# A change to a kernel

A Trainium2 kernel in raw Bass. Each change is traced through the code before it is run; then its result is given, and at the end why.

## The inputs

The reference program's inputs, by name, type and shape:

~~~text
x: float32 [8, 512, 256]
ctx_1024: float32 [8, 512, 256]
mask_Bx1xSxS2_ik1: int32 [8, 1, 512, 512]
L0_attn_ln_w: float32 [256]
L0_attn_ln_b: float32 [256]
L0_attn_in_proj_w: float32 [1288, 256]
L0_attn_conv_w: float32 [768, 4]
L0_attn_conv_b: float32 [768]
L0_attn_dt_bias: float32 [8]
L0_attn_A_log: float32 [8]
L0_attn_D: float32 [8]
L0_attn_norm_w: float32 [512]
L0_attn_out_proj_w: float32 [256, 512]
L0_xattn_adj: float32 [512, 512]
L0_xattn_Wq: float32 [256, 256]
L0_xattn_bq: float32 [256]
L0_xattn_Wk: float32 [256, 256]
L0_xattn_bk: float32 [256]
L0_xattn_Wv: float32 [256, 256]
L0_xattn_bv: float32 [256]
L0_xattn_Wo: float32 [256, 256]
L0_xattn_bo: float32 [256]
L0_ffn_tile_sigs: float32 [8, 32]
L0_ffn_W: float32 [8, 256, 256]
L0_ffn_b: float32 [8, 256]
~~~

## The kernel

This version passes the check below. Parts that the changes do not touch are left out, as marked.

~~~python
from contextlib import ExitStack
import numpy as np
import concourse.bass as bass
from concourse import mybir
F32 = mybir.dt.float32
F32R = mybir.dt.float32r
I32 = mybir.dt.int32
U32 = mybir.dt.uint32
ALU = mybir.AluOpType
ACT = mybir.ActivationFunctionType
AX = mybir.AxisListType
P = 128
B, S, E = 8, 512, 256
C = S // P
KE = E // P
DI, DS, NH, HD, DC = 512, 128, 8, 64, 4
KI = DI // P
CT = (DI + 2 * DS) // P
AH, AD = 16, 16
# ... lines 20 to 23 left out
UNITS = C * AH
GROUPS = C * G
HP = AH // 2
PRE = 3
RING = 4
# ... lines 29 to 32 left out
NT = 8
PD = 32
EPS = 1e-5
MASKED = -1e30
SEG = 32
# ... lines 38 to 49 stand in the diff
STAGES = {
    ("ln1",): {"dve": -1130, "pool": -1180}, ("ln2",): {"dve": -1070}, ("ln2r",): {"dve": -725, "pool": -695, "sp": -325},
    ("lnT",): {"pe": -1000, "act": -990}, ("dt1",): {"pe": -965, "act": -950, "dve": -935}, ("dtT",): {"pe": -950, "act": -965}, ("bc", 4): {"pe": -915, "act": -915},
    ("conv", 4): {"pool": -840}, ("bc", 5): {"pe": -865, "act": -855}, ("conv", 5): {"dve": -840}, ("bc", 0): {"pe": -830, "act": -840},
# ... lines 54 to 89 left out
FIRST = {
# ... lines 91 to 124 left out
    ("inter", 3): {"pe": -125, "dve": -88}, ("sdec", 3): {"pool": 420}, ("intra", 3): {"pe": -85, "dve": -36}, ("state", 3): {"pe": 450, "dve": 650},
    ("gate", 3): {"act": 152, "dve": -15}, ("gate2", 3): {"dve": 190, "pool": 250}, ("o", 3): {"pe": -70, "act": -36},
    ("x1", 3): {"pe": 200, "dve": 270, "pool": 404}, ("xq", 3): {"dve": 280, "pool": 740}, ("q1", 3): {"pe": 405, "act": 382},
    ("q2", 3): {"pe": 540, "act": 517}, ("qsplit", 3): {"dve": 835, "sp": 667}, ("qin", 3): {"sp": 915}, ("cwb",): {"dve": -1800},
# ... lines 129 to 136 stand in the diff
        todo = []
        for b in range(B):
            for stage, where in STAGES.items():
# ... lines 140 to 152 left out
S_BANKS = 3
# ... lines 154 to 164 left out
def build(nc, t):
    ctx = ExitStack()
    with ctx:
        def sb(name, shape, dt=F32):
            return ctx.enter_context(nc.sbuf_tensor(name, shape, dt))
        def sem(name):
# ... lines 171 to 184 stand in the diff
        lnw, lnb = sb("lnw", [P, KE]), sb("lnb", [P, KE])
        cw, cb = sb("cw", [P, CT, DC]), sb("cb", [P, CT])
        dtb, nega = sb("dtb", [P, C, NH]), sb("nega", [P, NH])
# ... lines 188 to 195 left out
        st, mv, ve, rs = sb("st", [P, C, 6]), sb("mv", [P, C, 2]), sb("ve", [P, C, 2]), sb("rs", [P, C, 2])
        xnr = sb("xnr", [P, 2, C, E])
# ... lines 198 to 207 stand in the diff
        L = sb("L", [P, NH, P])
# ... lines 209 to 215 stand in the diff
        tap = ygT
        state = sb("state", [P, NH, HD])
        sdec = state
        ss, se, rr = sb("ss", [P, 1]), sb("se", [P, 1]), sb("rr", [P, 1])
        st2, mv2, ve2, r2 = sb("st2", [P, 6]), sb("mv2", [P, 2]), sb("ve2", [P, 1]), sb("r2", [P, 1])
        kf = zt
        kp = sb("kp", [P, 2, KE, S], F32R)
        xqT, qf = sb("xqT", [P, KE, P]), sb("qf", [P, KE, P])
        qp = sb("qp", [P, 2, KE, P], F32R)
        vas = [sb(f"va_{i}", [P, C, AH, VW]) for i in range(2)]
        ams = [sb(f"am_{i}", [P, C, S]) for i in range(2)]
        q_st = sb("q_st", [P, 2, AH, P], F32R)
        k_st = sb("k_st", [P, HP, S], F32R)
        T = sb("T", [P, RING, S])
# ... lines 230 to 234 left out
        OnT = sb("OnT", [P, KE, P])
        row_of, expert_of = sb("row_of", [P, BLOCKS], I32), sb("expert_of", [P, BLOCKS], I32)
# ... lines 237 to 250 stand in the diff
        ps = [ctx.enter_context(nc.psum_tensor(f"ps{i}", [P, 512], F32)) for i in range(S_BANKS)]
        pt = [ctx.enter_context(nc.psum_tensor(f"pt{i}", [P, 512], F32)) for i in range(2)]
        po = ctx.enter_context(nc.psum_tensor("po", [P, 512], F32))
        ident_in, ln_in, w_in, consts, kv_in, more_consts = (sem(n) for n in ("ident_in", "ln_in", "w_in", "consts", "kv_in", "more_consts"))
        m_full = [sem(f"m_full{k}") for k in range(M_BANKS)]
        m_read = [sem(f"m_read{k}") for k in range(M_BANKS)]
        setup = {n: sem(f"setup_{n}") for n in ("act", "dve", "pool", "scaled", "pad", "zeros", "sums")}
        PER = dict(
            x_loaded=16, ctx_loaded=16, mask_loaded0=16, mask_loaded1=16, stats=C, mean_var=C, var_eps=2, rstd=1, normed=C, ln_x=C, residual=1,
            conv_pool=0, tap_product=0, conv_dve=0, tanh=CT, silu=CT, z_tanh=C, dt_step=12, dt_exp=1, dt_series=2, dt_ready=4, gram_masked=C, decay_mask=2 * C, L=2 * C,
# ... lines 261 to 264 left out
            pv=GROUPS, sums_out=C, sums_turned=C, recip=C, heads_normed=C,
            x2_out0=16 * 2, x2_out1=16 * 2)
        sems = {n: sem(n) for n in PER}
        def at(name, b, k):
            return max(b * PER[name] + k, 0)
# ... lines 270 to 273 left out
        def full(name, b):
            return m_full[tile(name, b) % M_BANKS]
        def read(name, b):
            return m_read[tile(name, b) % M_BANKS]
        def latest(names, b):
            return max((n for n in names if (n, b) in M_TILES), key=lambda n: M_TILES[n, b], default=names[0])
        def full_at(name, b):
            return tile(name, b) // M_BANKS + 1 if b >= 0 else 0
        def read_at(name, b):
            return full_at(name, b)
        def free_at(name, b):
# ... lines 285 to 293 stand in the diff
            rcol[_k] = rt[:, _n:_n + _w]
            _n += _w
        tmp = kp[:, :, :, :].rearrange("p o k s -> p (o k s)").bitcast(F32)
        pos_e, sig_e = tmp[0:PD, 0:S], tmp[0:PD, S:S + NT]
        LEFT, RIGHT, OH, ST = 0, 800, 960, 1000
# ... lines 299 to 316 left out
        def evac_by(u):
            return "evac_dve" if u % AH in EVAC_DVE else "evac_act"
        def evac_at(u):
            return u // AH * (len(EVAC_DVE) if u % AH in EVAC_DVE else AH - len(EVAC_DVE)) + sum(1 for w in range(u % AH + 1) if (w in EVAC_DVE) == (u % AH in EVAC_DVE))
# ... lines 321 to 329 left out
        with nc.allow_non_contiguous_dma("vectors of weights, once"), nc.Block() as block:
            @block.sync
            def _(sp):
# ... lines 333 to 357 left out
                def m(stg, b):
                    k = stg[0]
                    if k == "ln2r" and b + 1 < B:
                        sp.wait_ge(sems["normed"], at("normed", b, C))
# ... lines 362 to 364 left out
                        sp.wait_ge(sems["k_out"], at("k_out", b, 16 * 4))
# ... lines 366 to 369 left out
                        sp.wait_ge(sems["row_max"], at("row_max", b - 1, 0))
# ... lines 371 to 376 left out
                                sp.dma_start(k_d[b, hl, kt * P:(kt + 1) * P, :], kp[:, hl, kt, :].bitcast(F32)).then_inc(sems["k_out"], 16)
                    if stg == ("v", 1) and b + 1 < B:
                        last = latest([("k", 0), ("k", 1), ("v", 0), ("v", 1)], b)
# ... lines 380 to 388 left out
                    if k == "kin":
                        g = stg[1]
                        sp.wait_ge(sems["k_out"], at("k_out", b, 16 * 4))
# ... lines 392 to 397 left out
                        q_in(b, c)
# ... lines 399 to 412 stand in the diff
                    return pe.matmul(out, lhsT, rhs, start=first, stop=last)
# ... lines 414 to 429 left out
                        pe.wait_ge(sems["normed"], at("normed", b, C))
# ... lines 431 to 494 left out
                        pe.wait_ge(sems["silu"], at("silu", b, CT))
# ... lines 496 to 526 left out
                        pe.wait_ge(sems["y_gated"], at("y_gated", b, c + 1))
# ... lines 528 to 594 left out
                    pe.wait_ge(sems["row_max"], at("row_max", a, u + 1 - S_BANKS))
# ... lines 596 to 603 left out
                    ins.then_inc(sems["turned"], 1)
                def pv(a, n):
# ... lines 606 to 612 left out
                    for u in range(HG * n, HG * (n + 1)):
                        if u == HG * (n + 1) - 1 or evac_by(u) != evac_by(HG * (n + 1) - 1):
                            pe.wait_ge(sems[evac_by(u)], at(evac_by(u), a, evac_at(u)))
# ... lines 616 to 621 left out
                    ins.then_inc(sems["pv"], 1)
                def turn_out(a, qt):
                    pe.wait_ge(sems["sums_out"], at("sums_out", a, qt + 1))
# ... lines 625 to 630 stand in the diff
                        score(a, u)
                    b, v = divmod(s_ - LEAD - LAG, UNITS)
# ... lines 633 to 637 left out
                    if 0 <= a < B and v % HG == 0:
                        pv(a, v // HG)
                    a, v = divmod(s_ - LEAD - OUT - 1, UNITS)
                    if 0 <= a < B and v % AH == 0:
# ... lines 642 to 667 stand in the diff
                    act.dma_start(dst, src).then_inc(loaded, 16)
                def m(stg, b):
# ... lines 670 to 678 left out
                    if k == "lnT":
                        last = latest([("bc", i) for i in range(CT)] + [("z", c) for c in range(C)], b - 1)
                        act.wait_ge(full(last, b - 1), full_at(last, b - 1))
# ... lines 682 to 687 stand in the diff
                        act.copy(th[:, 0, 0:P], bank(("dtT",), b)[:, 0:P]).then_inc(read(("dtT",), b), 1)
                    if k == "dt1":
# ... lines 690 to 744 left out
                        act.wait_ge(sems["y_gated"], at("y_gated", b, c + 1))
                        act.activation(sq[:, :], yg[:, :, :].rearrange("p h d -> p (h d)"), ACT.Square, accum_out=ss[:, :]).then_inc(sems["sumsq"], 1)
# ... lines 747 to 779 left out
                def silu(b, mt):
                    act.wait_ge(sems[conv_by(mt, b)], taps_at(mt, b, DC))
                    act.wait_ge(sems["silu"], at("silu", b, mt_order(mt) - 1))
                    act.activation(th[:, mt_order(mt) % 2, :], xc[:, mt, :], ACT.Tanh).then_inc(sems["tanh"], 1)
                def evac(a, v):
                    n = v // HG
                    act.wait_ge(sems["turned"], at("turned", a, v + 1))
                    act.wait_ge(sems["pv"], at("pv", a, n - 1))
                    act.copy(PT[:, n % 2, v % HG, :, :].rearrange("p k i -> p (k i)"), pt[v % 2][:, :]).then_inc(sems["evac_act"], 1)
                def take_sums(a, qt):
# ... lines 790 to 795 stand in the diff
                for s_ in range(SLOTS):
                    a, u = divmod(s_ - LEAD, UNITS)
# ... lines 798 to 802 left out
                    a, v = divmod(s_ - LEAD - OUT, UNITS)
                    if 0 <= a < B and v % AH == 0:
# ... lines 805 to 825 stand in the diff
                    ins.then_inc(step["f_routed"], 1)
                    routed[0] += 1
# ... lines 828 to 839 left out
                product = bank(stg, b)
# ... lines 841 to 856 left out
                    then(dve.tensor_tensor(before, over(segs, [P, NT, NT], 1), rcol["before"].rearrange("p (a b) -> p a b", b=NT), ALU.mult))
# ... lines 858 to 888 left out
                    dve.tensor_copy(row_of[:, :], held).then_inc(step["f_rows"], 1)
            @block.vector
            def _(dve):
# ... lines 892 to 899 left out
                def m(stg, b):
# ... lines 901 to 925 left out
                            dve.bn_stats(st[:, c, :], x_in[:, c, :]).then_inc(sems["stats"], 1)
                        dve.wait_ge(sems["ln_x"], at("ln_x", b, 0))
                        for c in range(C):
                            dve.wait_ge(sems["stats"], at("stats", b, c + 1))
# ... lines 930 to 934 left out
                        dve.wait_ge(sems["rstd"], at("rstd", b, 1))
# ... lines 936 to 938 left out
                            dve.tensor_scalar(xn[:, c, :], x_in[:, c, :], mv[:, c, 0:1], rs[:, c, 1:2], ALU.subtract, ALU.mult).then_inc(sems["normed"], 1)
# ... lines 940 to 943 left out
                            dve.tensor_scalar(xr[:, c, :], x_in[:, c, :], mv[:, c, 0:1], rs[:, c, 0:1], ALU.subtract, ALU.mult).then_inc(sems["ln_x"], 1)
# ... lines 945 to 990 left out
                        dve.wait_ge(sems["y_gated"], at("y_gated", b, c))
# ... lines 992 to 997 left out
                            dve.wait_ge(sems["pv"], at("pv", b - 1, 0))
# ... lines 999 to 1017 left out
                        dve.tensor_tensor(Gm[:, :], bank(("gb", c), b)[:, 0:P], triu[:, :], ALU.mult).then_inc(sems["gram_masked"], 1)
                        dve.tensor_copy(Bt[:, :], bank(("gb", c), b)[:, P:2 * P]).then_inc(read(("gb", c), b), 1)
# ... lines 1020 to 1032 left out
                            dve.wait_ge(sems["y_gated"], at("y_gated", b, c))
# ... lines 1034 to 1036 left out
                            dve.tensor_tensor(ti[:, :, :], v3(bank(("inter", c), b)[:, :]), ecum[:, 0, c, :].rearrange("p (h o) -> p h o", o=1).broadcast_to([P, NH, HD]), ALU.mult).then_inc(read(("inter", c), b), 1)
# ... lines 1038 to 1043 left out
                            dve.wait_ge(sems["y_gated"], at("y_gated", b, 0))
# ... lines 1045 to 1047 left out
                        dve.tensor_tensor(ti[:, :, :], v3(bank(("intra", c), b)[:, :]), src[:, :, :], ALU.add).then_inc(read(("intra", c), b), 1)
# ... lines 1049 to 1053 left out
                                dve.tensor_tensor(state[:, :, :], v3(bank(("state", c), b)[:, :]), sdec[:, :, :], ALU.add).then_inc(read(("state", c), b), 1)
                            else:
                                dve.wait_ge(full(("inter", C - 1), b - 1), full_at(("inter", C - 1), b - 1))
                                dve.tensor_copy(state[:, :, :], v3(bank(("state", c), b)[:, :])).then_inc(read(("state", c), b), 1)
                    if k == "gate":
                        c = stg[1]
                        dve.wait_ge(sems["sumsq"], at("sumsq", b, c))
# ... lines 1061 to 1066 left out
                        dve.tensor_tensor(yg[:, :, :], ti[:, :, :], zs[:, :].rearrange("p (h d) -> p h d", d=HD), ALU.mult).then_inc(sems["y_gated"], 1)
# ... lines 1068 to 1070 left out
                        dve.wait_ge(sems["sumsq"], at("sumsq", b, c + 1))
# ... lines 1072 to 1095 left out
                    if k == "ksplit":
                        dve.wait_ge(sems["k_out"], at("k_out", b, 0))
# ... lines 1098 to 1100 left out
                        for ct in range(KE):
                            dve.wait_ge(sems["k_high"], at("k_high", b, ct + 1))
                            dve.tensor_tensor(kp[:, 1, ct, :], kf[:, ct, :], kp[:, 0, ct, :].bitcast(F32), ALU.subtract).then_inc(sems["k_low"], 1)
                    if k == "qsplit":
                        c = stg[1]
                        dve.wait_ge(sems["q_out"], at("q_out", b, 16 * 4 * c))
                        dve.wait_ge(sems["q_biased"], at("q_biased", b, c + 1))
                        dve.wait_ge(read(("q", c), b), read_at(("q", c), b))
# ... lines 1109 to 1119 stand in the diff
                    dve.wait_ge(full(last, b - 1), full_at(last, b - 1))
                    dve.wait_ge(read(("bc", mt), b), read_at(("bc", mt), b))
                    dve.tensor_scalar(xc[:, mt, :], src[:, 0:S], cw[:, mt, 0:1], cb[:, mt:mt + 1], ALU.mult, ALU.add).then_inc(sems["conv_dve"], 1)
                    for j in range(1, DC):
                        dve.wait_ge(sems["conv_dve"], taps_at(mt, b, j))
                        dve.scalar_tensor_tensor(xc[:, mt, :], src[:, j:j + S], cw[:, mt, j:j + 1], xc[:, mt, :], ALU.mult, ALU.add).then_inc(sems["conv_dve"], 1)
                def silu(b, mt):
                    i = mt_order(mt)
                    dve.wait_ge(sems["tanh"], at("tanh", b, i + 1))
                    dve.scalar_tensor_tensor(xc[:, mt, :], th[:, i % 2, :], 1.0, xc[:, mt, :], ALU.add, ALU.mult).then_inc(sems["silu"], 1)
# ... lines 1130 to 1133 left out
                    dve.wait_ge(sems["turned"], at("turned", a, u + 1 - RING))
                    dve.wait_ge(sems["score"], at("score", a, u + 1))
                    dve.tensor_tensor_reduce(T[:, u % RING, :], ps[(a * UNITS + u) % S_BANKS][:, :], ams[a % 2][:, qt, :], -1.0, 3e38, ALU.add, ALU.min, nmx[:, u % RING:u % RING + 1]).then_inc(sems["row_max"], 1)
                def evac(a, v):
                    n = v // HG
                    dve.wait_ge(sems["turned"], at("turned", a, v + 1))
                    dve.wait_ge(sems["pv"], at("pv", a, n - 1))
# ... lines 1141 to 1152 left out
                for s_ in range(SLOTS):
# ... lines 1154 to 1159 left out
                    a, v = divmod(s_ - LEAD - OUT - 2, UNITS)
                    if 0 <= a < B and v % AH == 0:
# ... lines 1162 to 1196 stand in the diff
                    pool.memset(vas[i][:, :, :, :], 0.0).then_inc(setup["pool"], 1)
                    pool.wait_ge(setup["pool"], 2 * i + 1)
                    pool.memset(vas[i][:, :, :, AD:AD + 1], 1.0).then_inc(setup["pool"], 1)
                def conv(b, mt):
# ... lines 1201 to 1203 left out
                    last = latest([("gb", C - 1), ("xt", C - 1), ("inter", C - 1)], b - 1)
                    pool.wait_ge(full(last, b - 1), full_at(last, b - 1))
                    pool.wait_ge(full(("out", C - 1), b - 1), full_at(("out", C - 1), b - 1))
                    pool.wait_ge(read(("bc", mt), b), read_at(("bc", mt), b))
                    pool.tensor_scalar(xc[:, mt, :], src[:, 0:S], cw[:, mt, 0:1], cb[:, mt:mt + 1], ALU.mult, ALU.add).then_inc(sems["conv_pool"], 1)
                    for j in range(1, DC):
                        pool.wait_ge(sems["conv_pool"], DC * n + j if j > 1 else DC * n)
                        pool.tensor_scalar(tap[:, :, :].rearrange("p k i -> p (k i)"), src[:, j:j + S], cw[:, mt, j:j + 1], 0.0, ALU.mult, ALU.add).then_inc(sems["tap_product"], 1)
                        pool.wait_ge(sems["conv_pool"], DC * n + j)
                        pool.wait_ge(sems["tap_product"], (DC - 1) * n + j)
                        pool.tensor_tensor(xc[:, mt, :], xc[:, mt, :], tap[:, :, :].rearrange("p k i -> p (k i)"), ALU.add).then_inc(sems["conv_pool"], 1)
                def m(stg, b):
# ... lines 1216 to 1220 left out
                        pool.tensor_tensor(rs[:, :, :].rearrange("p c k -> p (c k)"), ve[:, :, :].rearrange("p c k -> p (c k)"), nhalf[:, 0:2 * C], ALU.pow).then_inc(sems["rstd"], 1)
                    if k == "ln2r":
                        pool.wait_ge(sems["ln_x"], at("ln_x", b, C))
# ... lines 1224 to 1242 left out
                            pool.wait_ge(sems["y_gated"], at("y_gated", b, c))
# ... lines 1244 to 1265 left out
                    if k == "gate2":
                        c = stg[1]
                        if c:
                            pool.wait_ge(read(("out", c - 1), b), read_at(("out", c - 1), b))
                        else:
                            pool.wait_ge(read(("out", C - 1), b - 1), read_at(("out", C - 1), b - 1))
                        pool.wait_ge(sems["meansq"], at("meansq", b, c + 1))
                        pool.tensor_tensor(rr[:, :], se[:, :], nhalf[:, 0:1], ALU.pow).then_inc(sems["gate_rstd"], 1)
                    if k == "x1":
                        c = stg[1]
# ... lines 1276 to 1323 stand in the diff
    ang = np.arange(S, dtype=np.float32)[:, None] * div
    pe = np.zeros((S, PD), np.float32)
    pe[:, 0::2], pe[:, 1::2] = np.sin(ang), np.cos(ang)
    return pe
def _route_table():
    p, t_ = np.arange(P), np.arange(NT)
    rows = dict(slot=np.arange(P), first=NT - t_, seg_at=SEG * np.arange(S // SEG), seg=np.arange(SEGS), before=(t_[None, :] < t_[:, None]).reshape(-1),
# ... lines 1331 to 1333 left out
def _arrays(x, ctx_1024, mask_Bx1xSxS2_ik1, **w):
# ... lines 1335 to 1339 left out
    return dict(
# ... lines 1341 to 1343 left out
        wz=lay(ip[:DI].T), wxbc=lay(ip[DI:DI + CT * P].T), wdt=lay(ip[DI + CT * P:].T),
# ... lines 1345 to 1349 left out
        w_f=lay(n["ffn_W"].transpose(2, 0, 1)), b_f=lay(n["ffn_b"]), sigs=lay(n["ffn_tile_sigs"].T), pe=lay(_positions().T), rt=_route_table(),
        ident=np.eye(P, dtype=np.float32), triu=(row <= col).astype(np.float32), stril=(row > col).astype(np.float32),
# ... lines 1352 to 1362 left out
~~~

## The check

Each version is built for the chip and then run in the instruction-level simulator with its race detector on. The run must end, and the outputs must be finite and agree with the reference within bounds. A version can fail by a data race, a semaphore race, a deadlock, NaN or inf, wrong values, a read of memory that it has not written, or a refusal by the build. The simulator fills memory that was never written with NaN and refuses most reads of bytes that still belong to an earlier tile.

## Change 1, to the kernel above

~~~diff
--- before.py
+++ after.py
@@ -38,12 +38,24 @@
 SEGS = S // SEG + NT
 BLOCKS = SEGS * SEG // P
 PAIRS = BLOCKS * B // 2
-BUFS = 5
 ROW = B * E
+LAST = B - 1
+AHEAD = 4
+PAIR = [(k, n) for k in range(AHEAD) for n in range(B // 2 - 1)] + [(k, B // 2 - 1) for k in range(AHEAD)] + [(k, n) for k in range(AHEAD, BLOCKS) for n in range(B // 2)]
+ROWS = [[(k, j) for j in range(B - 1)] for k in range(AHEAD)] + [[(k, B - 1) for k in range(AHEAD)]] + [[(k, j) for j in range(B)] for k in range(AHEAD, BLOCKS)]
+SUMMED = [max(i for i, (kk, n) in enumerate(PAIR) if kk == k) + 1 for k in range(BLOCKS)]
+STATS_IN = 3
+PLACED_IN = 2
+PLACE_AT = (0, 4, 14, 16)
+STATS_AT = [(g, (2 * n, 2 * n + 1)) for g in range(STATS_IN, AHEAD) for n in range(B // 2)] + [(None, None)] * 2 + [(AHEAD, range(AHEAD))] + [
+    (g, (2 * n, 2 * n + 1)) for g in range(AHEAD + 1, BLOCKS + 1) for n in range(B // 2)]
+def rows_of(i):
+    k, n = PAIR[i]
+    return k + 1 if k >= AHEAD else AHEAD if n == B // 2 - 1 else k
 RT = dict(slot=P, first=NT, seg_at=S // SEG, seg=SEGS, before=NT * NT, block_at=BLOCKS - 1, blk=BLOCKS, blk_slot=BLOCKS, pos1=C)
 CONV_ORDER = (4, 5, 0, 1, 2, 3)
 ROUTE_B = B - 2
-ONCE = {"cwb": 0, "prep": 0, "rload": ROUTE_B, "r0": ROUTE_B, "r1": ROUTE_B, "r2": ROUTE_B, "r3": ROUTE_B}
+ONCE = {"cwb": 0, "prep": 0, "rload": ROUTE_B, "r0": ROUTE_B, "r1": ROUTE_B, "r2": ROUTE_B, "r3": ROUTE_B, **{k: LAST for k in ("fw", "fb", "fg", "fs", "fr", "fl")}}
 def conv_split(b):
     return ((4, 1), (5, 0, 2, 3)) if b == 0 else ((4, 0, 2, 3), (5, 1))
 TICKS = 20
@@ -129,8 +141,20 @@
     ("prep",): {"dve": -1639}, ("rload",): {"sp": 775}, ("r0",): {"act": -2570}, ("r1",): {"pe": -2260, "dve": -1430}, ("r2",): {"pe": 1685, "dve": -45},
     ("r3",): {"pe": 200, "dve": -1425},
 }
+STAGES.update({("fw",): {"sp": 880}, ("fb",): {"pool": 600}})
+STAGES.update({("fg", k): {"pool": tick} for k, tick in enumerate((700, 820, 740, 780))})
+STAGES.update({("fs", k, n): {"dve": 980 + 80 * k + 20 * n} for k in range(STATS_IN) for n in range(B // 2)})
+STAGES.update({("fr", k): {"pool": 1045 + 80 * k} for k in range(STATS_IN)})
+STAGES.update({("fl", k, j): {"act": (1000, 1120)[k] + 20 * j} for k in range(PLACED_IN) for j in range(P // SEG)})
 LEAD = 96
 SLOTS = LEAD + B * UNITS + 16
+F_AT = SLOTS - 13
+F_PACE = 3
+def pairs_at(s_, ahead):
+    i, r = divmod(s_ - F_AT + ahead, F_PACE)
+    return [i] * (r == 0 and 0 <= i < PAIRS)
+def pairs_left(ahead):
+    return range((SLOTS - 1 - F_AT + ahead) // F_PACE + 1, PAIRS)
 def schedule():
     when = {e: [[] for _ in range(SLOTS)] for e in ("sp", "pe", "act", "dve", "pool")}
     for e in when:
@@ -171,14 +195,16 @@
             return ctx.enter_context(nc.semaphore(name))
         q_d = nc.dram_tensor("q_d", (B, C, 2, E, P), F32, kind="Internal").ap()
         k_d = nc.dram_tensor("k_d", (B, 2, E, S), F32, kind="Internal").ap()
-        x2_d = nc.dram_tensor("x2_d", (S, ROW), F32, kind="Internal").ap()
+        x2_early = nc.dram_tensor("x2_early", (S, LAST * E), F32, kind="Internal").ap()
+        x2_late = nc.dram_tensor("x2_late", (S, E), F32, kind="Internal").ap()
         ident = sb("ident", [P, P])
         triu = sb("triu", [P, P])
         stril = sb("stril", [P, P], F32R)
         ones = sb("ones", [P, P])
         nhalf = sb("nhalf", [P, 8])
-        wxbc = sb("wxbc", [P, KE, CT * P])
-        wz = sb("wz", [P, KE, DI])
+        proj = sb("proj", [P, KE * CT * P + KE * DI + PRE * (DC - 1 + S)])
+        wxbc = proj[:, 0:KE * CT * P].rearrange("p (k n) -> p k n", k=KE)
+        wz = proj[:, KE * CT * P:KE * CT * P + KE * DI].rearrange("p (k n) -> p k n", k=KE)
         wdt = sb("wdt", [P, KE, P // C])
         wout = sb("wout", [P, KI, E])
         wq, wk, wv, wo = (sb(n, [P, KE, E]) for n in ("wq", "wk", "wv", "wo"))
@@ -198,10 +224,11 @@
         xn, xr = xnr[:, 0, :, :], xnr[:, 1, :, :]
         x1, xq = sb("x1", [P, C, E]), xr
         xnT = sb("xnT", [P, KE, S])
-        pre = sb("pre", [P, PRE, DC - 1 + S])
+        pre = proj[:, KE * CT * P + KE * DI:].rearrange("p (n s) -> p n s", n=PRE)
         xc = sb("xc", [P, CT, S])
-        th, sq = sb("th", [P, 2, S]), sb("sq", [P, DI])
-        zt, zs = sb("zt", [P, 2, DI]), sb("zs", [P, DI])
+        tsz = sb("tsz", [P, 2 * S + 2 * DI])
+        th, sq, zs = tsz[:, 0:2 * S].rearrange("p (n s) -> p n s", n=2), tsz[:, 2 * S:2 * S + DI], tsz[:, 2 * S + DI:]
+        zt = sb("zt", [P, 2, DI])
         dts = sb("dts", [P, 8, C, NH])
         dt, dA = sb("dt", [P, C, NH]), sb("dA", [P, C, NH])
         ecum = sb("ecum", [P, 2, C, NH])
@@ -209,7 +236,8 @@
         dmask = sb("dmask", [P, 2, NH, P], F32R)
         dA2 = sb("dA2", [P, 2, C, NH], F32R)
         Gm, Bt = sb("Gm", [P, P]), sb("Bt", [P, DS])
-        xt, xdt, xw = (sb(n, [P, NH, HD]) for n in ("xt", "xdt", "xw"))
+        x3 = sb("x3", [P, 3, NH, HD])
+        xt, xdt, xw = x3[:, 0, :, :], x3[:, 1, :, :], x3[:, 2, :, :]
         xD = xt
         ti, yg = sb("ti", [P, NH, HD]), sb("yg", [P, NH, HD])
         ygT = sb("ygT", [P, KI, P])
@@ -237,14 +265,15 @@
         seg_expert = sb("seg_expert", [1, SEGS], I32)
         flat = PT[:, :, :, :, :].rearrange("p o h k i -> p (o h k i)")
         rt = kp[:, :, :, :].rearrange("p o k s -> p (o k s)").bitcast(F32)[:, 528:528 + sum(RT.values())]
-        w_f = flat[:, 0:KE * NT * E].rearrange("p (k t e) -> p k t e", k=KE, t=NT)
+        w_f = proj[:, 0:KE * NT * E].rearrange("p (k t e) -> p k t e", k=KE, t=NT)
         x_f = [kp[:, :, :, :].rearrange("p o k s -> p (o k s)").bitcast(F32), xnr[:, :, :, :].rearrange("p o c e -> p (o c e)"),
                xc[:, :, :].rearrange("p c s -> p (c s)")[:, 0:ROW], xio[:, :, :].rearrange("p i n -> p (i n)"),
-               T[:, :, :].rearrange("p r s -> p (r s)")]
-        seg_w = [ap[:, :, :].rearrange("p c s -> p (c s)").rearrange("p (j k e) -> p j k e", j=P // SEG, k=KE) for ap in ams]
-        b_f = pre[:, :, :].rearrange("p n s -> p (n s)")[:, 0:BLOCKS * E].rearrange("p (k e) -> p k e", e=E)
+               flat[:, 0:ROW], flat[:, ROW:2 * ROW]]
+        seg_w = [ap.rearrange("p (j k e) -> p j k e", j=P // SEG, k=KE) for ap in (
+            ams[0][:, :, :].rearrange("p c s -> p (c s)"), tsz[:, :], ams[1][:, :, :].rearrange("p c s -> p (c s)"), T[:, :, :].rearrange("p r s -> p (r s)"))]
+        b_f = x3[:, :, :, :].rearrange("p o h d -> p (o h d)")[:, 0:BLOCKS * E].rearrange("p (k e) -> p k e", e=E)
         n_f, t_f = zt, xnT
-        small = ti[:, :, :].rearrange("p h d -> p (h d)").rearrange("p (b n) -> p b n", b=2)
+        small = ti[:, :, :].rearrange("p h d -> p (h d)")[:, 0:10 * B * BLOCKS].rearrange("p (b n) -> p b n", b=BLOCKS)
         st_f, mv_f = small[:, :, 0:6 * B], small[:, :, 6 * B:8 * B]
         ve_f, r_f = small[:, :, 8 * B:9 * B], small[:, :, 9 * B:10 * B]
         pm = [ctx.enter_context(nc.psum_tensor(f"pm{i}", [P, 512], F32)) for i in range(M_BANKS)]
@@ -285,9 +314,9 @@
             return tile(name, b) // M_BANKS
         step = {n: sem(n) for n in (
             "f_signs", "f_routed", "f_onehot", "f_tables", "f_rows", "f_w", "f_placed", "f_b",
-            "f_stats", "f_mean_var", "f_var_eps", "f_rstd", "f_normed", "f_turned", "f_copied", "f_product", "f_sum", "f_biased")}
-        f_in = [sem(f"f_in{i}") for i in range(BUFS)]
-        f_out = [sem(f"f_out{i}") for i in range(BUFS)]
+            "f_stats", "f_mean_var", "f_var_eps", "f_rstd", "f_normed", "f_turned", "f_copied", "f_product", "f_sum", "f_biased", "f_x2_late", "f_out")}
+        f_in = [sem(f"f_in{k}") for k in range(BLOCKS)]
+        f_in_late = [sem(f"f_in_late{k}") for k in range(BLOCKS)]
         route_loads = sem("route_loads")
         rcol, _n = {}, 0
         for _k, _w in RT.items():
@@ -399,14 +428,20 @@
                     if k == "op":
                         q = stg[1]
                         sp.wait_ge(read(stg, b), read_at(stg, b))
-                        sp.dma_start(x2_d[q * P:(q + 1) * P, b * E:(b + 1) * E], x1[:, q, :]).then_inc(sems[f"x2_out{q % 2}"], 16)
+                        if b < LAST:
+                            sp.dma_start(x2_early[q * P:(q + 1) * P, b * E:(b + 1) * E], x1[:, q, :]).then_inc(sems[f"x2_out{q % 2}"], 16)
+                        else:
+                            sp.dma_start(x2_late[q * P:(q + 1) * P, :], x1[:, q, :]).then_inc(step["f_x2_late"], 16)
+                    if k == "fw":
+                        last = latest([("bc", i) for i in range(CT)] + [("z", c) for c in range(C)], b)
+                        sp.wait_ge(full(last, b), full_at(last, b))
+                        sp.wait_ge(sems["conv_dve"], DC * sum(len(conv_split(i)[1]) for i in range(B)))
+                        sp.wait_ge(sems["conv_pool"], DC * sum(len(conv_split(i)[0]) for i in range(B)))
+                        sp.dma_start(w_f, t["w_f"].rearrange("(k p) t e -> p k t e", p=P)).then_inc(step["f_w"], 16)
                 for s_ in range(SLOTS):
                     for stg, b in WHEN["sp"][s_]:
                         m(stg, b)
-                sp.wait_ge(sems["pv"], at("pv", B, 0))
-                sp.dma_start(w_f, t["w_f"].rearrange("(k p) t e -> p k t e", p=P)).then_inc(step["f_w"], 16)
-                for i in range(BUFS):
-                    sp.wait_ge(f_out[i], 16 * len(range(i, BLOCKS, BUFS)))
+                sp.wait_ge(step["f_out"], 16 * BLOCKS)
             @block.tensor
             def _(pe):
                 def mm(out, lhsT, rhs, first, last):
@@ -625,6 +660,30 @@
                     for g in range(G):
                         ins = pe.transpose(po[:, g * P:(g + 1) * P], OTs[:, g * P:(g + 1) * P], ident[:, :])
                     ins.then_inc(sems["sums_turned"], 1)
+                def pair(i):
+                    pe.wait_ge(step["f_normed"], 2 * (i + 1))
+                    pe.wait_ge(step["f_copied"], max(0, i - 1))
+                    if i < 2:
+                        pe.wait_ge(sems[evac_by(UNITS - 2 + i)], at(evac_by(UNITS - 2 + i), LAST, evac_at(UNITS - 2 + i)))
+                    for q in range(2 * KE):
+                        ins = pe.transpose(pt[i % 2][:, q * P:(q + 1) * P], n_f[:, i % 2, q * P:(q + 1) * P], ident[:, :])
+                    ins.then_inc(step["f_turned"], 1)
+                    if i:
+                        product(i - 1)
+                def product(i):
+                    pe.wait_ge(step["f_placed"], P // SEG * (PAIR[i][0] + 1))
+                    pe.wait_ge(step["f_copied"], i + 1)
+                    pe.wait_ge(step["f_sum"], max(0, i - 1))
+                    if i < 2:
+                        pe.wait_ge(sems["row_max"], at("row_max", B, 0))
+                    for h in range(2):
+                        for kt in range(KE):
+                            for j in range(P // SEG):
+                                ins = pe.matmul(ps[i % 2][SEG * j:SEG * (j + 1), h * E:(h + 1) * E],
+                                                t_f[:, i % 2, (h * KE + kt) * P + SEG * j:(h * KE + kt) * P + SEG * (j + 1)],
+                                                seg_w[PAIR[i][0] % AHEAD][:, j, kt, :],
+                                                start=(kt == 0), stop=(kt == KE - 1), tile_position=(0, SEG * j), skip_group_check=True)
+                    ins.then_inc(step["f_product"], 1)
                 for s_ in range(SLOTS):
                     a, u = divmod(s_ - LEAD, UNITS)
                     if 0 <= a < B and u % 2 == 0:
@@ -642,26 +701,11 @@
                         turn_out(a, v // AH)
                     for stg, b in WHEN["pe"][s_]:
                         m(stg, b)
-                for m_ in range(PAIRS + 1):
-                    if m_ < PAIRS:
-                        pe.wait_ge(step["f_normed"], 2 * (m_ + 1))
-                        pe.wait_ge(step["f_copied"], max(0, m_ - 1))
-                        for q in range(2 * KE):
-                            ins = pe.transpose(pt[m_ % 2][:, q * P:(q + 1) * P], n_f[:, m_ % 2, q * P:(q + 1) * P], ident[:, :])
-                        ins.then_inc(step["f_turned"], 1)
-                    if m_:
-                        w = m_ - 1
-                        pe.wait_ge(step["f_placed"], P // SEG * (w // (B // 2) + 1))
-                        pe.wait_ge(step["f_copied"], w + 1)
-                        pe.wait_ge(step["f_sum"], max(0, w - 1))
-                        for h in range(2):
-                            for kt in range(KE):
-                                for j in range(P // SEG):
-                                    ins = pe.matmul(ps[w % 2][SEG * j:SEG * (j + 1), h * E:(h + 1) * E],
-                                                    t_f[:, w % 2, (h * KE + kt) * P + SEG * j:(h * KE + kt) * P + SEG * (j + 1)],
-                                                    seg_w[w // (B // 2) % 2][:, j, kt, :],
-                                                    start=(kt == 0), stop=(kt == KE - 1), tile_position=(0, SEG * j), skip_group_check=True)
-                        ins.then_inc(step["f_product"], 1)
+                    for i in pairs_at(s_, 0):
+                        pair(i)
+                for i in pairs_left(0):
+                    pair(i)
+                product(PAIRS - 1)
             @block.scalar
             def _(act):
                 for (dst, src), loaded in act_loads:
@@ -682,6 +726,8 @@
                         for kt in range(KE):
                             act.wait_ge(full(("lnT", kt), b), full_at(("lnT", kt), b))
                             act.activation(xnT[:, kt, :], bank(("lnT", kt), b)[:, :], ACT.Identity, bias=lnb[:, kt:kt + 1], scale=lnw[:, kt:kt + 1]).then_inc(read(("lnT", kt), b), 1)
+                    if k == "fl":
+                        place(stg[1], stg[2])
                     if k == "dtT":
                         act.wait_ge(sems["silu"], at("silu", b, 0))
                         act.wait_ge(full(("dtT",), b), full_at(("dtT",), b))
@@ -790,6 +836,31 @@
                     act.wait_ge(sems["pv"], at("pv", a, G * (qt + 1)))
                     act.wait_ge(sems["sums_turned"], at("sums_turned", a, qt))
                     act.copy(OTs[:, :], po[:, :]).then_inc(sems["sums_out"], 1)
+                def place(k, j):
+                    if j == 0 and k == 0:
+                        act.wait_ge(step["f_rows"], 1)
+                        act.wait_ge(step["f_w"], 16)
+                        act.wait_ge(sems["row_max"], at("row_max", LAST, 0))
+                    if j == 0 and k == 1:
+                        act.wait_ge(sems["sumsq"], at("sumsq", B, 0))
+                        act.wait_ge(sems["y_gated"], at("y_gated", B, 0))
+                        act.wait_ge(sems["silu"], at("silu", B, 0))
+                    if j == 0 and k == 2:
+                        act.wait_ge(sems["row_max"], at("row_max", B, 0))
+                    if j == 0 and k == 3:
+                        act.wait_ge(sems["turned"], at("turned", B, 0))
+                    if j == 0 and k >= AHEAD:
+                        act.wait_ge(step["f_product"], SUMMED[k - AHEAD])
+                    expert = act.value_load(seg_expert[0:1, P // SEG * k + j:P // SEG * k + j + 1], min_val=0, max_val=NT - 1)
+                    act.copy(seg_w[k % AHEAD][:, j, :, :], w_f[:, :, bass.ds(expert, 1), :].rearrange("p k o e -> p k (o e)")).then_inc(step["f_placed"], 1)
+                def copy_pair(i):
+                    act.wait_ge(step["f_turned"], i + 1)
+                    act.wait_ge(step["f_product"], max(0, i - 1))
+                    act.copy(t_f[:, i % 2, :], pt[i % 2][:, :]).then_inc(step["f_copied"], 1)
+                    for k in range(PLACED_IN, BLOCKS):
+                        for j in range(P // SEG):
+                            if i == PLACE_AT[k - PLACED_IN] + j // (1 + (k == AHEAD)):
+                                place(k, j)
                 def exp(a, u):
                     act.wait_ge(sems["row_max"], at("row_max", a, u + 1))
                     act.activation(T[:, u % RING, :], T[:, u % RING, :], ACT.Exp, bias=nmx[:, u % RING:u % RING + 1], scale=-1.0).then_inc(sems["probs"], 1)
@@ -805,21 +876,10 @@
                         take_sums(a, v // AH)
                     for stg, b in WHEN["act"][s_]:
                         m(stg, b)
-                def place(k):
-                    act.wait_ge(step["f_product"], B // 2 * max(0, k - 1))
-                    for j in range(P // SEG):
-                        expert = act.value_load(seg_expert[0:1, P // SEG * k + j:P // SEG * k + j + 1], min_val=0, max_val=NT - 1)
-                        act.copy(seg_w[k % 2][:, j, :, :], w_f[:, :, bass.ds(expert, 1), :].rearrange("p k o e -> p k (o e)")).then_inc(step["f_placed"], 1)
-                act.wait_ge(step["f_rows"], 1)
-                act.wait_ge(step["f_w"], 16)
-                place(0)
-                place(1)
-                for m_ in range(PAIRS):
-                    if m_ % (B // 2) == 2 and 1 < m_ // (B // 2) + 1 < BLOCKS:
-                        place(m_ // (B // 2) + 1)
-                    act.wait_ge(step["f_turned"], m_ + 1)
-                    act.wait_ge(step["f_product"], max(0, m_ - 1))
-                    act.copy(t_f[:, m_ % 2, :], pt[m_ % 2][:, :]).then_inc(step["f_copied"], 1)
+                    for i in pairs_at(s_, -1):
+                        copy_pair(i)
+                for i in pairs_left(-1):
+                    copy_pair(i)
             routed = [0]
             def route(dve, stg, b):
                 def then(ins):
@@ -1109,11 +1169,53 @@
                         dve.tensor_copy(qp[:, 0, :, :], qf[:, :, :]).then_inc(sems["q_high"], 1)
                         dve.wait_ge(sems["q_high"], at("q_high", b, c + 1))
                         dve.tensor_tensor(qp[:, 1, :, :], qf[:, :, :], qp[:, 0, :, :].bitcast(F32), ALU.subtract).then_inc(sems["q_low"], 1)
+                    if k == "fs":
+                        stats(stg[1], (2 * stg[2], 2 * stg[2] + 1))
                     if k == "op":
                         q = stg[1]
                         dve.wait_ge(full(stg, b), full_at(stg, b))
                         dve.wait_ge(sems["x1_bias"], at("x1_bias", b, q + 1))
                         dve.tensor_tensor(x1[:, q, :], bank(stg, b)[:, 0:E], x1[:, q, :], ALU.add).then_inc(read(stg, b), 1)
+                def stats(g, rows):
+                    done = sum(len(ROWS[i]) for i in range(g))
+                    for o, (k, j) in enumerate(ROWS[g]):
+                        if o in rows:
+                            if g != AHEAD and j == 0:
+                                dve.wait_ge(f_in[k], 16)
+                            if j == B - 1:
+                                dve.wait_ge(f_in_late[k], 16)
+                            dve.bn_stats(st_f[:, k, 6 * j:6 * (j + 1)], x_f[k][:, j * E:(j + 1) * E]).then_inc(step["f_stats"], 1)
+                    for o, (k, j) in enumerate(ROWS[g]):
+                        if o in rows:
+                            dve.wait_ge(step["f_stats"], done + o + 1)
+                            dve.bn_aggr(mv_f[:, k, 2 * j:2 * j + 2], st_f[:, k, 6 * j:6 * (j + 1)]).then_inc(step["f_mean_var"], 1)
+                    if len(ROWS[g]) - 1 in rows:
+                        dve.wait_ge(step["f_mean_var"], done + len(ROWS[g]))
+                        var = mv_f[:, :, :].rearrange("p b (j o) -> p b j o", o=2)[:, :, :, 1:2]
+                        ve = ve_f[:, :, :].rearrange("p b (j o) -> p b j o", o=1)
+                        if g == AHEAD:
+                            dve.tensor_scalar(ve[:, 0:AHEAD, B - 1, :], var[:, 0:AHEAD, B - 1, :], EPS, None, ALU.add).then_inc(step["f_var_eps"], 1)
+                        else:
+                            k, w = ROWS[g][0][0], len(ROWS[g])
+                            dve.tensor_scalar(ve[:, k, 0:w, :], var[:, k, 0:w, :], EPS, None, ALU.add).then_inc(step["f_var_eps"], 1)
+                def normalise(i):
+                    k, n = PAIR[i]
+                    dve.wait_ge(step["f_rstd"], rows_of(i) + 1)
+                    dve.wait_ge(step["f_turned"], max(0, i - 1))
+                    for j in (2 * n, 2 * n + 1):
+                        dve.tensor_scalar(n_f[:, i % 2, j % 2 * E:(j % 2 + 1) * E], x_f[k][:, j * E:(j + 1) * E], mv_f[:, k, 2 * j:2 * j + 1], r_f[:, k, j:j + 1],
+                                          ALU.subtract, ALU.mult).then_inc(step["f_normed"], 1)
+                    g, part = (STATS_AT[i] if i < len(STATS_AT) else (None, None))
+                    if g is not None:
+                        stats(g, part)
+                    if i >= 2:
+                        add_product(i - 2)
+                def add_product(i):
+                    k, n = PAIR[i]
+                    dve.wait_ge(step["f_biased"], i + 1)
+                    dve.wait_ge(step["f_product"], i + 1)
+                    two = x_f[k][:, 2 * n * E:2 * (n + 1) * E]
+                    dve.tensor_tensor(two, ps[i % 2][:, :], two, ALU.add).then_inc(step["f_sum"], 1)
                 def conv(b, mt):
                     src = pre[:, mt_order(mt) % PRE, :]
                     last = latest([("gb", C - 1), ("xt", C - 1), ("inter", C - 1)], b - 1)
@@ -1162,35 +1264,12 @@
                         norm_heads(a, v // AH)
                     for stg, b in WHEN["dve"][s_]:
                         m(stg, b)
-                def stats(k, rows):
-                    if rows[0] == 0:
-                        dve.wait_ge(f_in[k % BUFS], 16 * (k // BUFS + 1))
-                        dve.wait_ge(step["f_normed"], B * max(0, k - 1))
-                    for j in rows:
-                        dve.bn_stats(st_f[:, k % 2, 6 * j:6 * (j + 1)], x_f[k % BUFS][:, j * E:(j + 1) * E]).then_inc(step["f_stats"], 1)
-                    for j in rows:
-                        dve.wait_ge(step["f_stats"], B * k + j + 1)
-                        dve.bn_aggr(mv_f[:, k % 2, 2 * j:2 * j + 2], st_f[:, k % 2, 6 * j:6 * (j + 1)]).then_inc(step["f_mean_var"], 1)
-                    if rows[-1] == B - 1:
-                        dve.wait_ge(step["f_mean_var"], B * (k + 1))
-                        dve.tensor_scalar(ve_f[:, k % 2, :].rearrange("p (j o) -> p j o", o=1), mv_f[:, k % 2, :].rearrange("p (j o) -> p j o", o=2)[:, :, 1:2], EPS, None, ALU.add).then_inc(step["f_var_eps"], 1)
-                stats(0, range(B))
-                for m_ in range(PAIRS + 2):
-                    k, n = m_ // (B // 2), m_ % (B // 2)
-                    if m_ < PAIRS:
-                        dve.wait_ge(step["f_rstd"], k + 1)
-                        dve.wait_ge(step["f_turned"], max(0, m_ - 1))
-                        for j in (2 * n, 2 * n + 1):
-                            dve.tensor_scalar(n_f[:, m_ % 2, j % 2 * E:(j % 2 + 1) * E], x_f[k % BUFS][:, j * E:(j + 1) * E], mv_f[:, k % 2, 2 * j:2 * j + 1], r_f[:, k % 2, j:j + 1],
-                                              ALU.subtract, ALU.mult).then_inc(step["f_normed"], 1)
-                        if k + 1 < BLOCKS:
-                            stats(k + 1, (2 * n, 2 * n + 1))
-                    if m_ >= 2:
-                        w = m_ - 2
-                        dve.wait_ge(step["f_biased"], w + 1)
-                        dve.wait_ge(step["f_product"], w + 1)
-                        two = x_f[w // (B // 2) % BUFS][:, w % (B // 2) * 2 * E:(w % (B // 2) + 1) * 2 * E]
-                        dve.tensor_tensor(two, ps[w % 2][:, :], two, ALU.add).then_inc(step["f_sum"], 1)
+                    for i in pairs_at(s_, 1):
+                        normalise(i)
+                for i in pairs_left(1):
+                    normalise(i)
+                for i in (PAIRS - 2, PAIRS - 1):
+                    add_product(i)
             @block.gpsimd
             def _(pool):
                 for i in range(2):
@@ -1276,48 +1355,77 @@
                         pool.wait_ge(sems["query_normed"], at("query_normed", b, c))
                         pool.wait_ge(sems["var_eps2"], at("var_eps2", b, c + 1))
                         pool.tensor_tensor(r2[:, :], ve2[:, :], nhalf[:, 0:1], ALU.pow).then_inc(sems["rstd2"], 1)
+                    if k == "fg":
+                        k = stg[1]
+                        if k == 0:
+                            pool.wait_ge(step["f_rows"], 1)
+                            for i in range(2):
+                                pool.wait_ge(sems[f"x2_out{i}"], at(f"x2_out{i}", LAST, 0))
+                            pool.wait_ge(sems["k_out"], at("k_out", b + 1, 0))
+                        if k == 1:
+                            pool.wait_ge(full(("xqT", C - 1), b), full_at(("xqT", C - 1), b))
+                        if k == 2:
+                            last = latest([("gb", C - 1), ("xt", C - 1), ("inter", C - 1)], b)
+                            pool.wait_ge(full(last, b), full_at(last, b))
+                        if k == 3:
+                            last = latest([("k", 0), ("k", 1), ("v", 0), ("v", 1)], b)
+                            pool.wait_ge(full(last, b), full_at(last, b))
+                            pool.wait_ge(sems["normed"], at("normed", b, C))
+                            pool.wait_ge(sems["ln_x"], at("ln_x", b, C))
+                        early(k)
+                    if k == "fb":
+                        pool.wait_ge(read(("intra", C - 1), b), read_at(("intra", C - 1), b))
+                        pool.wait_ge(full(("state", C - 2), b), full_at(("state", C - 2), b))
+                        for i in range(BLOCKS):
+                            pool.indirect_dma_start(b_f[:, i, :], None, t["b_f"], bass.IndirectOffsetOnAxis(expert_of[:, i:i + 1].bitcast(U32), 0),
+                                                    bounds_check=NT - 1, oob_is_err=False).then_inc(step["f_b"], 16)
+                    if k == "fr":
+                        rstd(stg[1])
                     if k == "xq":
                         c = stg[1]
                         pool.wait_ge(sems["query_normed"], at("query_normed", b, c + 1))
                         pool.tensor_tensor(x1[:, c, :], x1[:, c, :], bob[:, :], ALU.add).then_inc(sems["x1_bias"], 1)
+                def early(k):
+                    pool.indirect_dma_start(x_f[k][:, 0:LAST * E], None, x2_early, bass.IndirectOffsetOnAxis(row_of[:, k:k + 1].bitcast(U32), 0),
+                                            bounds_check=S - 1, oob_is_err=False).then_inc(f_in[k], 16)
+                def rstd(g):
+                    pool.wait_ge(step["f_var_eps"], g + 1)
+                    if g == AHEAD:
+                        pool.tensor_tensor(r_f[:, 0:AHEAD, B - 1:B], ve_f[:, 0:AHEAD, B - 1:B], nhalf[:, 0:AHEAD].rearrange("p (k o) -> p k o", o=1), ALU.pow).then_inc(step["f_rstd"], 1)
+                    else:
+                        k, w = ROWS[g][0][0], len(ROWS[g])
+                        pool.tensor_tensor(r_f[:, k, 0:w], ve_f[:, k, 0:w], nhalf[:, 0:w], ALU.pow).then_inc(step["f_rstd"], 1)
                 for s_ in range(SLOTS):
                     for stg, b in WHEN["pool"][s_]:
                         m(stg, b)
-                def gather(k):
-                    pool.indirect_dma_start(x_f[k % BUFS], None, x2_d, bass.IndirectOffsetOnAxis(row_of[:, k:k + 1].bitcast(U32), 0),
-                                            bounds_check=S - 1, oob_is_err=False).then_inc(f_in[k % BUFS], 16)
-                pool.wait_ge(step["f_rows"], 1)
-                pool.wait_ge(sems["conv_dve"], DC * sum(len(conv_split(b)[1]) for b in range(B)))
-                pool.wait_ge(sems["conv_pool"], DC * sum(len(conv_split(b)[0]) for b in range(B)))
-                for k in range(BLOCKS):
-                    pool.indirect_dma_start(b_f[:, k, :], None, t["b_f"], bass.IndirectOffsetOnAxis(expert_of[:, k:k + 1].bitcast(U32), 0),
-                                            bounds_check=NT - 1, oob_is_err=False).then_inc(step["f_b"], 16)
-                pool.wait_ge(sems["x2_out0"], at("x2_out0", B, 0))
-                pool.wait_ge(sems["x2_out1"], at("x2_out1", B, 0))
-                for k in range(BUFS):
-                    gather(k)
+                def late(k):
+                    pool.indirect_dma_start(x_f[k][:, LAST * E:ROW], None, x2_late, bass.IndirectOffsetOnAxis(row_of[:, k:k + 1].bitcast(U32), 0),
+                                            bounds_check=S - 1, oob_is_err=False).then_inc(f_in_late[k], 16)
+                def bias(i):
+                    k, n = PAIR[i]
+                    pool.wait_ge(step["f_normed"], 2 * (i + 1))
+                    rows = x_f[k][:, 2 * n * E:2 * (n + 1) * E].rearrange("p (b e) -> p b e", e=E)
+                    pool.tensor_tensor(rows, rows, b_f[:, k, :].rearrange("p (o e) -> p o e", o=1).broadcast_to([P, 2, E]), ALU.add).then_inc(step["f_biased"], 1)
+                def scatter(k):
+                    pool.wait_ge(step["f_sum"], SUMMED[k])
+                    pool.indirect_dma_start(t["out"], bass.IndirectOffsetOnAxis(row_of[:, k:k + 1].bitcast(U32), 0), x_f[k], None,
+                                            bounds_check=S - 1, oob_is_err=False).then_inc(step["f_out"], 16)
                 pool.wait_ge(step["f_b"], 16 * BLOCKS)
-                def rstd(k):
-                    pool.wait_ge(step["f_var_eps"], k + 1)
-                    pool.tensor_tensor(r_f[:, k % 2, :], ve_f[:, k % 2, :], nhalf[:, 0:B], ALU.pow).then_inc(step["f_rstd"], 1)
-                def scatter(k):
-                    pool.wait_ge(step["f_sum"], B // 2 * (k + 1))
-                    pool.indirect_dma_start(t["out"], bass.IndirectOffsetOnAxis(row_of[:, k:k + 1].bitcast(U32), 0), x_f[k % BUFS], None,
-                                            bounds_check=S - 1, oob_is_err=False).then_inc(f_out[k % BUFS], 16)
-                rstd(0)
-                for m_ in range(PAIRS):
-                    k, n = m_ // (B // 2), m_ % (B // 2)
-                    pool.wait_ge(step["f_normed"], 2 * (m_ + 1))
-                    rows = x_f[k % BUFS][:, 2 * n * E:2 * (n + 1) * E].rearrange("p (b e) -> p b e", e=E)
-                    pool.tensor_tensor(rows, rows, b_f[:, k, :].rearrange("p (o e) -> p o e", o=1).broadcast_to([P, 2, E]), ALU.add).then_inc(step["f_biased"], 1)
-                    if n == 1 and k:
-                        scatter(k - 1)
-                    if n == 3:
-                        if k + 1 < BLOCKS:
-                            rstd(k + 1)
-                        if k and k - 1 + BUFS < BLOCKS:
-                            pool.wait_ge(f_out[(k - 1) % BUFS], 16 * ((k - 1) // BUFS + 1))
-                            gather(k - 1 + BUFS)
+                for i in range(PAIRS):
+                    if i == 1:
+                        pool.wait_ge(sems["pv"], at("pv", B, 0))
+                        for k in range(AHEAD, BLOCKS):
+                            early(k)
+                    if i == 3:
+                        pool.wait_ge(step["f_x2_late"], 16 * C)
+                        for k in range(BLOCKS):
+                            late(k)
+                    bias(i)
+                    if i < len(STATS_AT) and STATS_AT[i][0] is not None and len(ROWS[STATS_AT[i][0]]) - 1 in STATS_AT[i][1]:
+                        rstd(STATS_AT[i][0])
+                    for k in range(BLOCKS):
+                        if SUMMED[k] + 1 == i:
+                            scatter(k)
                 scatter(BLOCKS - 1)
 def _positions():
     div = np.exp(np.arange(0, PD, 2, dtype=np.float32) * np.float32(-np.log(10000.0) / PD))
~~~

### Trace

1. Hunks in order.
- Constants: `PAIR`, `ROWS`, `SUMMED`, `STATS_AT`, `PLACE_AT` replace block order; `BUFS` goes.
- `STAGES`: `fw`, `fb`, `fg`, `fs`, `fr`, `fl` run once, at b=7. `pairs_at` and `pairs_left` spread the pairs over slots.
- DRAM: `x2_d` becomes `x2_early` and `x2_late`.
- SBUF: `proj` holds wxbc, wz, pre; `tsz` holds th, sq, zs; `x3` holds xt, xdt, xw. `w_f`, `x_f`, `seg_w`, `b_f`, `small` move.
- Semaphores: `f_x2_late`, `f_out`, and per-block `f_in`, `f_in_late`.
- Each engine's tail moves into its slot loop.

2. Constants. SEGS = 24, BLOCKS = 6, PAIRS = 24. `PAIR` is 0..11 = blocks 0-3 with n 0-2, 12..15 = (k,3), 16..23 = blocks 4 and 5. `SUMMED` = 13,14,15,16,20,24. `ROWS` has seven groups: four of 7 rows, one of 4, two of 8. `STATS_AT`: i=0..3 group 3, i=6 group 4, i=7..10 group 5, i=11..14 group 6. `rows_of`: pair 9 needs group 3, pair 12 group 4, pair 16 group 5, pair 20 group 6. Each is complete well before (i=3, 6, 10, 14).

3. Shapes. `proj` is 1536 + 1024 + 1545 = 4105 floats, and `w_f` needs 4096. `tsz`, ams and T are 2048 each = 4·2·256. `x3` is 1536 = 6·256. `small` is 6·80 = 480 of 512. `flat` held 4096 before, so the two halves of 2048 fit. `nhalf` is 8 wide and at most 8 are read. The new names are access patterns where tensors stood, and the printed code already indexes xn and xr that way. SBUF growth is nil, as the tensors are merged.

4. Is `w_f` written into proj too early? `fw` waits for the last bc or z matmul of b=7, and for `conv_dve` and `conv_pool` at their totals, so both weight views and every read of pre are finished. Closed by those three waits.

5. Are the early gathers safe?
- `early(0)` overwrites kp: `k_out` at (8, 0) means every store out of kp has landed, and `f_rows` ends the use of rt.
- `early(1)` overwrites xnr after `full(("xqT", C - 1), b)`; PE completes in order, so the earlier transposes of xn and xq are done.
- `early(2)` uses the same gb/xt/inter wait that conv places before writing xc.
- `early(3)` waits for k/v matmuls, `normed` and `ln_x`, which read xio.
- Blocks 4 and 5 wait for `pv` at B, after which PT has no reader.
The source is `x2_early`: `x2_out0` and `x2_out1` at (7, 0) = 224 each, exactly seven batches of 32. Batch 7 writes another tensor, so there is no overlap.

6. Does a partial DMA count mislead a wait? The Trainium skill on DMA says only the full count shows that data has landed. `f_in[k]` and `f_in_late[k]` carry one DMA each; `f_x2_late` waits for 64 of 64, `f_b` 96 of 96, `f_out` 96 of 96. All are totals.

7. `b_f` over x3. `fb` waits for `read(("intra", C - 1), b)` and `full(("state", C - 2), b)`. Intra 3 covers xdt, and state 2 covers xw through chunk 2. FIRST also names ("state", 3); a matmul for it at b=7 would read xw with no printed wait before `fb`. Whether it is issued lies in left-out lines (schedule filter, PE state stage), so this stays undecided. The state after the last chunk is not needed, since state 0 of each batch copies rather than adds.

8. `seg_w`. Block 0 is ams[0]: `row_max` at (7, 0) ends batch 6, and batch 7 reads ams[1]. Block 1 is tsz: `sumsq`, `y_gated` and `silu` at B end sq, zs and th. Block 2 is ams[1] after `row_max` B. Block 3 is T after `turned` B. Reuse: `place(4)` waits `f_product` 13, and product(12) is the thirteenth, the last use of block 0; `place(5)` waits 14. Placement by pair: block 2 at 0..3, block 3 at 4..7, block 4 at 14,14,15,15, block 5 at 16..19. Products 6, 9, 16 and 20 need `f_placed` 12, 16, 20 and 24, all placed one or more copies earlier.

9. Statistics. Groups 0-2 run at ticks 980-1200, after the gates that use ti; DVE waited for `sumsq` behind the last `y_gated`. Each `bn_aggr` waits its `f_stats` count, the epsilon add waits `f_mean_var`, `rstd` waits `f_var_eps`, and normalise waits `f_rstd`. Group 4 waits `f_in_late` for blocks 0-3. `var[:, 0:AHEAD, B - 1, :]` is [P,4,1], matching ve and the reshaped nhalf. Same-engine reads are thus all covered.

10. Pair ring. Slots total 624 and F_AT = 611. DVE normalises 0..4 at 610, 613, 616, 619, 622, leaving from 5; PE pairs 0..4 at 611..623, leaving from 5; ACT copies 0..3 at 612..621, leaving from 4. No pair is skipped or repeated. zt guard: `f_turned` i-1. xnT guard: `f_product` i-1. pt guard: `f_copied` i-1, and for i<2 the evacuation of unit 62 or 63, which used pt[0] and pt[1]. ps guard: `f_sum` i-1, and `row_max` B at first. Does n_f overwrite kf? `f_rstd` 1 descends from `early(0)`, hence from `k_out`, so kf is dead.

11. Deadlock? normalise(2) calls add_product(0), which needs `f_biased` 1 and product(0) in PE pair 1 at slot 614. Pool reaches bias(0) after its slots and `f_b`. Pool i=1 needs `pv` B; normalise(3) at 619 needs bias(1). Pool i=3 needs all four op stores; the first consumer of bias(3) is normalise(5), after DVE's slots. normalise(4) needs only bias(2). LAG and OUT are not printed; a last pv placed later than slot 620 on PE would matter. Turn-out of the heads and op have to fit in the same 624 slots, which makes that placement unlikely.

12. Tail. At i=6 pool's rstd(4) waits `f_var_eps` 5, set in normalise(6) before add_product(4), whose bias(4) is done. Scatters at i=14, 15, 16, 17, 21 wait `f_sum` 13, 14, 15, 16, 20; normalise(14) does add_product(12), the thirteenth. The final scatter waits 24, supplied by the two trailing add_products. bias(i) waits both normalise reads of its own rows, so writing in place is ordered.

13. Weighing. No printed line gives a fault. The riskiest new access is the bias gather into x3, ordered by the intra read and state C-2 waits; next is normalise ahead of the op stages, closed by bias(3) being needed only after the slot loop. If it fails, a data race on xw or tsz through unseen lines would be met first, then a deadlock. The forecast is a pass.

Verdict before the run: it passes the check (chance of passing: 73 in 100).

### Result

The version passed the check.

## Why change 1 passed

A near version deadlocked:

~~~text
DeadlockException: Deadlock detected!
simulate(): machine quiescent with 10 timeline(s) still parked — deadlock:
  Core 0: PE waits for ACT, ACT waits for PE.
  Core 0: PE is stuck at I-11021 (EventSemaphore, just before kernel.py:681): f_copied (Sem200) is 9 and must be >= 10. ACT I-15258 (TensorCopy, kernel.py:858) would add 1, but comes 6 instructions after I-15241, where ACT is stuck; 14 more instructions would add to it.
  Core 0: ACT is stuck at I-15241 (TensorLoad, kernel.py:853): f_product (Sem201) is 9 and must be >= 13. PE I-11037 (Matmult, kernel.py:681) would add 1, but comes 16 instructions after I-11021, where PE is stuck; 14 more instructions would add to it.
[cut]
~~~

From that version to this one:

~~~diff
--- before.py
+++ after.py
@@ -47,4 +47,5 @@
 STATS_IN = 3
 PLACED_IN = 2
+PLACE_AT = (0, 4, 14, 16)
 STATS_AT = [(g, (2 * n, 2 * n + 1)) for g in range(STATS_IN, AHEAD) for n in range(B // 2)] + [(None, None)] * 2 + [(AHEAD, range(AHEAD))] + [
     (g, (2 * n, 2 * n + 1)) for g in range(AHEAD + 1, BLOCKS + 1) for n in range(B // 2)]
@@ -857,7 +858,8 @@
                     act.wait_ge(step["f_product"], max(0, i - 1))
                     act.copy(t_f[:, i % 2, :], pt[i % 2][:, :]).then_inc(step["f_copied"], 1)
-                    k, j = divmod(i, P // SEG)
-                    if PLACED_IN + k < BLOCKS:
-                        place(PLACED_IN + k, j)
+                    for k in range(PLACED_IN, BLOCKS):
+                        for j in range(P // SEG):
+                            if i == PLACE_AT[k - PLACED_IN] + j // (1 + (k == AHEAD)):
+                                place(k, j)
                 def exp(a, u):
                     act.wait_ge(sems["row_max"], at("row_max", a, u + 1))
~~~

The easiest break is in ACT's in-order stream. `copy_pair(i)` both raises `f_copied` and calls `place`. For the first reuse, block 4 into ams[0], `place` waits on `f_product` at `SUMMED[0]` = 13. The thirteenth increment is product(12), which needs `f_copied` 13, so `place(4, 0)` must follow copy 12 on ACT.

`PLACE_AT = (0, 4, 14, 16)` ensures this. `place(4, 0)` runs after copy 14, when `f_copied` is 15. Its four copies fall at i = 14, 14, 15, 15, so `f_placed` reaches 20 before product(16) needs it. `place(5, 0)` at i = 16 waits for 14, that is product(13), and block 5 is complete at i = 19, before product(20).

The near version used `divmod(i, P // SEG)`, which calls `place(4, 0)` at i = 8. The message fits exactly: ACT is stuck at a TensorLoad with `f_product` 9 where 13 is needed, and PE, at product(9), has `f_copied` 9 where 10 is needed. Copy 9 stands behind the stuck load.

The deciding rule comes from code and message: a wait must not need an increment that stands later on the same in-order engine.

On a chip. No chip run of this version is shown, and a pass in the simulator leaves that open.

The trace in hindsight. The forecast was right. The trace has one false step, step 1: not each engine's tail moves into its slot loop. Pool's pair loop stays after its slots, as step 11 itself says, and PE, ACT and DVE issue their later pairs after theirs through `pairs_left`. `small` does not move either; it stays in `ti` and is only sliced anew. Neither slip bears on the verdict. Step 8 came closest to the deciding point: it gave block 4's placement at 14,14,15,15 and its wait of 13. It checked that this wait covers the last use of block 0 and that products get their weights in time, but no more. It did not say that product(12) needs copy 12 issued first on ACT, and step 11's deadlock search left out this pair of waits. Step 13 ranked the bias gather into x3 first instead. Steps 7 and 11 rested on left-out lines (the state 3 schedule; LAG and OUT, where step 11 guessed "unlikely"). The pass shows that neither doubt led to a reported fault in this run.

To carry over. When one in-order engine both supplies copies and, between them, refills a reused buffer, find the last use of the old contents and check that every copy this use needs is issued before the refill's wait.
